# A change to a kernel

A Trainium2 kernel in raw Bass. Each change is traced through the code before it is run; then its result is given, and at the end why.

## The reference

~~~python
import numpy as np
import jax
import jax.numpy as jnp
def _softmax(x, axis=-1):
    return jax.nn.softmax(x, axis=axis)
def _gelu(x):
    return jax.nn.gelu(x, approximate=True)
def _silu(x):
    return jax.nn.silu(x)
def _sigmoid(x):
    return jax.nn.sigmoid(x)
def _layernorm(x, axis=-1, eps=1e-05):
    m = jnp.mean(x, axis=axis, keepdims=True)
    v = jnp.var(x, axis=axis, keepdims=True)
    return (x - m) / jnp.sqrt(v + eps)
def _scatter_add(tgt, idx, src, axis=0):
    return tgt.at[idx].add(src)
def _segment_sum(src, seg, n):
    return jax.ops.segment_sum(src, seg, n)
kernel_name = 'mk_gnn_ffn_d1_gnn_r8_c888c3'
def setup_inputs(seed: int=0):
    np.random.seed(seed)
    _w = jnp.asarray
    def _rec_inputs():
        import jax
        import jax.numpy as jnp
        _gk = jax.random.key(seed)
        x = -0.0002117 + 1 * jax.random.normal(jax.random.fold_in(_gk, 1), (6250, 256), jnp.float32)
        src = jax.random.randint(jax.random.fold_in(_gk, 2), (100000,), 0, 6250, jnp.int32)
        dst = jnp.minimum((6250 * jax.random.uniform(jax.random.fold_in(_gk, 3), (100000,)) ** 2.0).astype(jnp.int32), 49999)
        _o = jnp.argsort(dst, stable=True)
        src = src[_o]
        dst = dst[_o]
        return (x, src, dst)
    x, src, dst = _rec_inputs()
    def _L0_gnn_setup():
        import jax, jax.numpy as jnp
        import numpy as np
        N_NODES = 12500
        N_EDGES = 40000
        D_MODEL = 256
        D_Q = D_MODEL // 16
        key = jax.random.key(seed)
        k1, k2, k3, k4 = jax.random.split(key, 4)
        Xe = jax.random.normal(k1, (N_NODES, D_MODEL), dtype=jnp.float32)
        src = jax.random.randint(k2, (N_EDGES,), 0, N_NODES, dtype=jnp.int64)
        dst = jax.random.randint(k3, (N_EDGES,), 0, N_NODES, dtype=jnp.int64)
        W_dis = jax.random.normal(k4, (D_Q, D_MODEL), dtype=jnp.float32) * (1.0 / np.sqrt(D_MODEL))
        return {'Xe': Xe, 'src': src, 'dst': dst, 'W_dis': W_dis}
    _L0_gnn_all = _L0_gnn_setup()
    _L0_gnn_in = {k: v for k, v in _L0_gnn_all.items() if k in ('W_dis',)}
    del _L0_gnn_all
    def _L0_ffn_setup():
        import jax, jax.numpy as jnp
        import numpy as np
        BN_EPS = 0.001
        def _bn(h, g, b, m, v):
            return g * (h - m) * jax.lax.rsqrt(v + BN_EPS) + b
        key = jax.random.key(seed)
        ks = jax.random.split(key, 8)
        B, F, Df = (256, 64, 256)
        E, H, D = (8, 256, 256)
        s1 = 1.0 / np.sqrt(Df)
        s2 = 1.0 / np.sqrt(H)
        return {'x': jax.random.normal(ks[0], (B, F, Df), jnp.float32), 'Wr': jax.random.normal(ks[1], (Df, E), jnp.float32) * s1, 'br': jnp.zeros((E,), jnp.float32), 'W1': jax.random.normal(ks[2], (E, Df, H), jnp.float32) * s1, 'b1': jnp.zeros((E, H), jnp.float32), 'g1': jnp.ones((E, H), jnp.float32), 'be1': jnp.zeros((E, H), jnp.float32), 'm1': jnp.zeros((E, H), jnp.float32), 'v1': jnp.ones((E, H), jnp.float32), 'W2': jax.random.normal(ks[3], (E, H, H), jnp.float32) * s2, 'b2': jnp.zeros((E, H), jnp.float32), 'g2': jnp.ones((E, H), jnp.float32), 'be2': jnp.zeros((E, H), jnp.float32), 'm2': jnp.zeros((E, H), jnp.float32), 'v2': jnp.ones((E, H), jnp.float32), 'Wo': jax.random.normal(ks[4], (E, H, D), jnp.float32) * s2, 'bo': jnp.zeros((E, D), jnp.float32)}
    _L0_ffn_all = _L0_ffn_setup()
    _L0_ffn_in = {k: v for k, v in _L0_ffn_all.items() if k in ('Wr', 'br', 'W1', 'b1', 'g1', 'be1', 'm1', 'v1', 'W2', 'b2', 'g2', 'be2', 'm2', 'v2', 'Wo', 'bo')}
    del _L0_ffn_all
    return {'x': x, 'src': src, 'dst': dst, 'L0_gnn_W_dis': _L0_gnn_in['W_dis'], 'L0_ffn_Wr': _L0_ffn_in['Wr'], 'L0_ffn_br': _L0_ffn_in['br'], 'L0_ffn_W1': _L0_ffn_in['W1'], 'L0_ffn_b1': _L0_ffn_in['b1'], 'L0_ffn_g1': _L0_ffn_in['g1'], 'L0_ffn_be1': _L0_ffn_in['be1'], 'L0_ffn_m1': _L0_ffn_in['m1'], 'L0_ffn_v1': _L0_ffn_in['v1'], 'L0_ffn_W2': _L0_ffn_in['W2'], 'L0_ffn_b2': _L0_ffn_in['b2'], 'L0_ffn_g2': _L0_ffn_in['g2'], 'L0_ffn_be2': _L0_ffn_in['be2'], 'L0_ffn_m2': _L0_ffn_in['m2'], 'L0_ffn_v2': _L0_ffn_in['v2'], 'L0_ffn_Wo': _L0_ffn_in['Wo'], 'L0_ffn_bo': _L0_ffn_in['bo']}
def reference(x, src, dst, L0_gnn_W_dis, L0_ffn_Wr, L0_ffn_br, L0_ffn_W1, L0_ffn_b1, L0_ffn_g1, L0_ffn_be1, L0_ffn_m1, L0_ffn_v1, L0_ffn_W2, L0_ffn_b2, L0_ffn_g2, L0_ffn_be2, L0_ffn_m2, L0_ffn_v2, L0_ffn_Wo, L0_ffn_bo):
    import jax
    import jax.numpy as jnp
    def _L0_gnn_ref(Xe, src, dst, W_dis):
        import jax, jax.numpy as jnp
        import numpy as np
        N_NODES = 12500
        N_EDGES = 40000
        D_MODEL = 256
        D_Q = D_MODEL // 16
        n_nodes = Xe.shape[0]
        q = Xe @ W_dis.T * 0.25
        E = jnp.sum(q[src] * q[dst], axis=-1)
        aij = jax.nn.relu(E)
        rij = jax.nn.relu(-E)
        A_sum = jax.ops.segment_sum(aij, dst, num_segments=n_nodes)
        R_sum = jax.ops.segment_sum(rij, dst, num_segments=n_nodes)
        XeA_sum = jax.ops.segment_sum(Xe[src] * aij[:, None], dst, num_segments=n_nodes)
        denom = A_sum + R_sum + 0.01
        Xe_trans = (XeA_sum + Xe * R_sum[:, None]) / denom[:, None]
        return Xe_trans
    def _L0_ffn_ref(x, Wr, br, W1, b1, g1, be1, m1, v1, W2, b2, g2, be2, m2, v2, Wo, bo):
        import jax, jax.numpy as jnp
        import numpy as np
        BN_EPS = 0.001
        def _bn(h, g, b, m, v):
            return g * (h - m) * jax.lax.rsqrt(v + BN_EPS) + b
        feat = jnp.mean(x, axis=0)
        w = jax.nn.softmax(feat @ Wr + br, axis=-1)
        h = jnp.einsum('bfd,edh->bfeh', x, W1) + b1
        h = jax.nn.relu(_bn(h, g1, be1, m1, v1))
        h = jnp.einsum('bfeh,ehk->bfek', h, W2) + b2
        h = jax.nn.relu(_bn(h, g2, be2, m2, v2))
        y = jnp.einsum('bfeh,ehd->bfed', h, Wo) + bo
        return jnp.einsum('bfed,fe->bfd', y, w)
    x = x + _L0_gnn_ref(_layernorm(x, axis=-1), src, dst, L0_gnn_W_dis)
    x = x + _L0_ffn_ref(_layernorm(x, axis=-1)[None], L0_ffn_Wr, L0_ffn_br, L0_ffn_W1, L0_ffn_b1, L0_ffn_g1, L0_ffn_be1, L0_ffn_m1, L0_ffn_v1, L0_ffn_W2, L0_ffn_b2, L0_ffn_g2, L0_ffn_be2, L0_ffn_m2, L0_ffn_v2, L0_ffn_Wo, L0_ffn_bo)[0]
    return x
_drawn_inputs = setup_inputs
def setup_inputs(seed=0):
    import zlib
    import numpy as np
    out = dict(_drawn_inputs(seed))
    spreads = {'L0_ffn_br': (0.0, 0.36),
     'L0_ffn_b1': (0.0, 0.481),
     'L0_ffn_g1': (1.0, 0.2),
     'L0_ffn_be1': (0.0, 0.491),
     'L0_ffn_m1': (0.0, 0.479),
     'L0_ffn_v1': (1.0, 0.6),
     'L0_ffn_b2': (0.0, 0.343),
     'L0_ffn_g2': (1.0, 0.2),
     'L0_ffn_be2': (0.0, 0.359),
     'L0_ffn_m2': (0.0, 0.354),
     'L0_ffn_v2': (1.0, 0.6),
     'L0_ffn_bo': (0.0, 0.1)}
    factors = {}
    for name, (base, spread) in spreads.items():
        noise = np.random.default_rng([zlib.crc32(name.encode()), seed]).standard_normal(out[name].shape)
        drawn = base * np.exp(spread * noise) if base else spread * noise
        out[name] = jnp.asarray(drawn.astype(out[name].dtype))
    for name, factor in factors.items():
        out[name] = (out[name] * factor).astype(out[name].dtype)
    return out
~~~

## The kernel

This version passes the check below. Parts that the changes do not touch are left out, as marked.

~~~python
from contextlib import ExitStack
import concourse.bass as bass
from concourse import mybir
from concourse.alu_op_type import AluOpType as ALU
ACT = mybir.ActivationFunctionType
AX = mybir.AxisListType
F32 = mybir.dt.float32
F32R = mybir.dt.float32r
BF16 = mybir.dt.bfloat16
I32 = mybir.dt.int32
DVE_ENGINE = mybir.EngineType.DVE
PE_ENGINE = mybir.EngineType.PE
P = 128
def graph_mixture(nc, x, src, dst, w_dis, wr, br, bn1, bn2, w1, w2, wo, bo, out):
    N, D = x.shape
    E = src.shape[0]
    Q = w_dis.shape[0]
    NE = wr.shape[1]
    KC = D // P
    NB = -(-N // P)
    TAIL = N - (NB - 1) * P
# ... lines 22 to 27 left out
    UN = 2
    STEPS = -(-(NT + NB - 1) // (SB * UN)) * SB * UN
    NBATCH = STEPS // SB
    SH = STEPS // 2
    ROW = D + Q
    MW = D + 2
    LN_EPS, BN_EPS, DEN_EPS = 1e-5, 1e-3, 0.01
    PAD = float(1 << 20)
    GB = 3
    NG = -(-NB // GB)
# ... lines 38 to 44 stand in the diff
    table_ap, rows_ap, gates_ap = xn_table.ap(), dst_rows.ap(), gate_rows.ap()
    top, graph = ExitStack(), ExitStack()
    with top:
        def sem(name):
            return top.enter_context(nc.semaphore(name))
        def sb(ctx, name, shape, dt):
            return ctx.enter_context(nc.sbuf_tensor(name, shape, dt, side="right" if ctx is graph else "left"))
        bank = [top.enter_context(nc.psum_tensor(f"bank{i}", [P, 512], F32)) for i in range(8)]
        wh = sb(top, "wh", [P, 3 * NE, KC * D], F32R)
        wl = sb(top, "wl", [P, 3 * NE, KC * D], F32R)
# ... lines 55 to 59 left out
        bo_sb = sb(top, "bo_sb", [NE, D], F32)
# ... lines 61 to 63 left out
        q_parts = sb(graph, "q_parts", [P, NB * 3 * Q], BF16)
        at = sb(graph, "at", [P, NBATCH, SB], I32)
# ... lines 66 to 69 left out
        with ExitStack() as pa:
            x_tile = sb(pa, "x_tile", [P, 2, LC, D], F32)
            xnq = sb(pa, "xnq", [P, 2, LC, ROW], F32)
            raw2 = sb(pa, "raw2", [P, 2, KC * D], F32)
            late = xnq[:].rearrange("p a b r -> p (a b r)")[:, 2 * LC * ROW - 4 * KC * D:]
            raw = [raw2[:, 0, :], raw2[:, 1, :]] + [late[:, n * KC * D:(n + 1) * KC * D] for n in range(4)]
            assert 4 * KC * D <= LC * ROW
# ... lines 77 to 101 left out
            wd_in = sb(pa, "wd_in", [Q, D], F32)
            wd_t = sb(pa, "wd_t", [P, KC, Q], F32)
            par_in = [t[0:2 * NE, n, :].bitcast(F32) for t in (dst_i, src_i) for n in range(5)]
            par = sb(pa, "par", [P, 10, 2 * NE], F32)
            xt = sb(pa, "xt", [P, 2, KC * P], F32)
            stats = sb(pa, "stats", [P, LC, 6], F32)
            mv = sb(pa, "mv", [P, LC, 2], F32)
            var = sb(pa, "var", [P, LC], F32)
            sd = sb(pa, "sd", [P, LC], F32)
            rstd = sb(pa, "rstd", [P, LC], F32)
            qr = sb(pa, "qr", [P, LC * Q], F32)
            qr2 = sb(pa, "qr2", [P, LC * Q], F32)
# ... lines 114 to 127 left out
            table_out, xnq_free = [sem("table_out0"), sem("table_out1")], sem("xnq_free")
            def chunks(eng, body):
                with eng.Fori(0, CH // 2) as it:
                    body(it * 2, LC, 0)
                    body(it * 2 + 1, LC, 1)
                body(CH, 1, 0)
            block = pa.enter_context(nc.Block())
            @block.sync
            def _(sp):
                sp.wait_ge(cleared, 2)
                for a, t in ((dst, dst_i), (src, src_i)):
                    sp.dma_start(t[:, 0:TC - 1, :], a[0:FULL * P].rearrange("(c p e) -> p c e", p=P, e=P)).then_inc(edges_in, 16)
                    sp.dma_start(t[0:LAST, TC - 1, :], a[FULL * P:(NT - 1) * P].rearrange("(p e) -> p e", e=P)).then_inc(edges_in, 16)
                    sp.dma_start(t[LAST:LAST + 1, TC - 1, 0:ETAIL], a[(NT - 1) * P:E].rearrange("(p e) -> p e", p=1)).then_inc(edges_in, 16)
                sp.dma_start(wd_in[:], w_dis).then_inc(small_in, 16)
                sp.dma_start(wr_sb[:], wr.rearrange("(k p) e -> p k e", p=P)).then_inc(small_in, 16)
                sp.dma_start(br_sb[:], br.partition_broadcast(P)).then_inc(small_in, 16)
                sp.dma_start(bo_sb[:], bo).then_inc(small_in, 16)
                def load_x(c, par):
                    sp.dma_start(x_tile[:, par], x[bass.ds(c * (LC * P), LC * P), :].rearrange("(b p) d -> p b d", p=P)).then_inc(x_in[par], 16)
                def load_w(n):
                    if n >= RB:
                        sp.wait_ge(lo_done, n - RB + 1)
                    sp.dma_start(raw[n % RB].rearrange("p (k h) -> p k h", k=KC),
# ... lines 152 to 155 left out
                sp.wait_ge(n_ready, 1)
                for n, a in enumerate((*bn1, *bn2)):
                    sp.dma_start(par_in[n], a.rearrange("e (m p) -> (e m) p", p=P)).then_inc(small_in, 16)
# ... lines 159 to 161 left out
                with sp.Fori(1, CH // 2) as it:
                    for par_ in range(2):
                        sp.wait_ge(xn_ready, it * 2 + par_ - 1)
                        load_x(it * 2 + par_, par_)
                sp.wait_ge(tail_cleared, 1)
                sp.dma_start(x_tile[0:TAIL, 0, 0, :], x[(NB - 1) * P:N, :]).then_inc(x_in[0], 16)
                sp.wait_ge(rowt_copied, TC)
                flat = rows_ap.rearrange("k (s e) -> (k s) e", e=P)
                whole = STEPS // P
                sp.dma_start(flat[0:whole * P, :].rearrange("(c p) e -> p c e", p=P), rows_sb[:, 0:whole, :]).then_inc(rows_out, 16)
                sp.dma_start(flat[whole * P:STEPS, :], rows_sb[0:STEPS - whole * P, whole, :]).then_inc(rows_out, 16)
                sp.wait_ge(rows_out, 32)
            @block.gpsimd
            def _(pool):
# ... lines 176 to 186 left out
                               allow_small_or_imprecise_dtypes=True).then_inc(consts, 1)
                nc.gpsimd.iota(iota[:], pattern=[[1, P]], base=0, channel_multiplier=0,
                               allow_small_or_imprecise_dtypes=True).then_inc(consts, 1)
                nc.gpsimd.iota(lane[:], pattern=[[0, 1]], base=0, channel_multiplier=1,
                               allow_small_or_imprecise_dtypes=True).then_inc(consts, 1)
                for n in range(3 * NE):
# ... lines 193 to 205 stand in the diff
                    act.wait_ge(raw_in[n % RB], 16 * (n // RB + 1))
                    nc.scalar.copy(wh[:, n, :], raw[n % RB]).then_inc(hi_done, 1)
                def deviations(c):
                    act.wait_ge(var_ready, c + 1)
                    nc.scalar.activation(sd[:], var[:], ACT.Sqrt).then_inc(sd_ready, 1)
                def body(c, nb, par_):
                    for j in range(nb):
                        act.wait_ge(xt_done, c * LC + j + 1)
                        nc.scalar.copy(xt[:, j % 2, :], bank[j % 2][:, 0:KC * P]).then_inc(xt_copied, 1)
                        if j == LC - 4:
                            deviations(c + 1)
                    act.wait_ge(q_done, c * LC + nb)
                    nc.scalar.mul(xnq[:, par_, 0:nb, D:ROW], bank[2][:, 0:nb * Q].rearrange("p (b q) -> p b q", q=Q), 0.25).then_inc(q_copied, 1)
# ... lines 219 to 221 left out
                chunks(act, body)
            @block.tensor
            def _(pe):
# ... lines 225 to 229 left out
                for c in range(TC):
                    pe.wait_ge(sel_ready, c + 1)
                    for n, lhs in enumerate((src_f[:, c, :], dst_f[:, c, :], t_fs[:, c:c + 1].broadcast_to([P, P]))):
                        for h in range(2):
                            mm = nc.tensor.matmul(bank[2 * n + h][:, 0:SH], lhs, sels[c % 2][:, h * SH:(h + 1) * SH],
# ... lines 235 to 249 left out
                def body(c, nb, par_):
                    pe.wait_ge(xn_ready, c + 1)
                    for j in range(nb + 1):
                        if j < nb:
                            if j >= 2:
                                pe.wait_ge(xt_copied, c * LC + j - 1)
                            for k in range(KC):
                                mm = nc.tensor.transpose(bank[j % 2][:, k * P:(k + 1) * P], xnq[:, par_, j, k * P:(k + 1) * P], ident[:])
                            mm.then_inc(xt_done, 1)
                        if j >= 1:
                            pe.wait_ge(xt_copied, c * LC + j)
                            for k in range(KC):
                                mm = nc.tensor.matmul(bank[2][:, (j - 1) * Q:j * Q], xt[:, (j - 1) % 2, k * P:(k + 1) * P], wd_t[:, k, :],
                                                      start=(k == 0), stop=(k == KC - 1))
                            mm.then_inc(q_done, 1)
                chunks(pe, body)
            @block.vector
            def _(dve):
# ... lines 268 to 314 left out
                def norm(c, nb, par_):
                    dve.wait_ge(x_in[par_], (c - par_) * 8 + 16)
                    for j in range(nb):
                        last = V.bn_stats(stats[:, j, :], x_tile[:, par_, j, :])
                    link_c(last)
                    V.memset(scan[:, 0:1], 0.0)
                    for j in range(nb):
                        last = V.bn_aggr(mv[:, j, :], stats[:, j, :])
                    link_c(last)
                    V.tensor_scalar(var[:, 0:nb], mv[:, 0:nb, 1], LN_EPS, None, ALU.add).then_inc(var_ready, 1)
                    dve.wait_ge(sd_ready, c + 1)
                    link_c(V.reciprocal(rstd[:, 0:nb], sd[:, 0:nb]))
                    dve.wait_ge(xnq_free, c + 1)
                    for j in range(nb):
                        last = V.tensor_scalar(xnq[:, par_, j, 0:D], x_tile[:, par_, j, :], mv[:, j, 0:1], rstd[:, j:j + 1], ALU.subtract, ALU.mult)
                    last.then_inc(xn_ready, 1)
                def split_q(c, nb, par_):
                    dve.wait_ge(q_copied, c + 1)
                    qv = xnq[:, par_, 0:nb, D:ROW]
                    qp = q_parts[:, bass.ds(c * (LC * 3 * Q), nb * 3 * Q)].rearrange("p (b t q) -> p b t q", t=3, q=Q)
# ... lines 335 to 343 left out
                    assert here[1] % per == 0, here
                here[0] = base
                norm(0, LC, 0)
# ... lines 347 to 351 left out
                for h in range(2):
                    cols = slice(h * SH, (h + 1) * SH)
                    V.tensor_copy(srcv[:, cols], bank[0 + h][:, 0:SH])
                    V.scalar_tensor_tensor(out=dstv[:, cols], in0=iota_s[:, cols], scalar=-float(P), in1=bank[2 + h][:, 0:SH],
                                           op0=ALU.mult, op1=ALU.add)
                    link(V.tensor_tensor(below[:, cols], iota_s[:, cols], bank[4 + h][:, 0:SH], ALU.add))
                V.tensor_scalar(atall[0:1, :], below[0:1, :], float(NB - 1), float(MW), ALU.min, ALU.mult)
                V.tensor_scalar(atall[32:33, :], below[32:33, :], float(NB - 1), float(3 * Q), ALU.min, ALU.mult)
# ... lines 360 to 371 left out
                with dve.Fori(0, CH // 2 - 1) as it:
                    here[0], here[1] = it * (2 * per) + base, 0
                    norm(it * 2 + 1, LC, 1)
                    split_q(it * 2, LC, 0)
                    norm(it * 2 + 2, LC, 0)
                    split_q(it * 2 + 1, LC, 1)
# ... lines 378 to 398 left out
        with ExitStack() as pb:
# ... lines 400 to 422 left out
            def _(sp):
                with sp.Fori(0, ITERS) as it:
                    for u in range(UN):
                        k = it * UN + u
                        sp.wait_ge(qd_done, k + 1)
# ... lines 428 to 430 left out
            def _(pool):
                with pool.Fori(0, ITERS) as it:
                    for u in range(UN):
# ... lines 434 to 436 left out
                        for s in range(SB):
                            pool.indirect_dma_start(out=rowsv[:, u, s, :], out_offset=None, in_=table_ap,
                                                    in_offset=bass.IndirectOffsetOnAxis(ap=index[:, u, s:s + 1], axis=0)).then_inc(gathered[u], 16)
# ... lines 440 to 451 left out
                def body(k, n, u, after):
                    pe.wait_ge(hot_ready, k + 1)
                    for s in range(SB):
                        if s == 4 and after >= 2:
                            q_of_destinations(k + 2, u)
                        pe.wait_ge(msg_ready, n + (s + 1))
                        pe.wait_ge(added, n + (s + 1))
                        nc.tensor.matmul(bank[s % 4][:, 0:MW], hot[:, u, s, :], msg[:, u, s, :],
                                         start=True, stop=True).then_inc(product, 1)
# ... lines 461 to 465 left out
            def _(act):
                def indices(k, u):
                    nc.scalar.copy(index[:, u, :], src_step[:, bass.ds(k, 1), :].rearrange("p k s -> p (k s)")).then_inc(index_ready, 1)
                def body(k, n, u, after):
                    act.wait_ge(weights_ready, k + 1 + UN)
                    act.wait_ge(gathered[u], (k - u) * (16 * SB // UN) + 16 * SB)
                    for s in range(SB):
                        nc.scalar.activation(msg[:, u, s, 0:D], rowsv[:, u, s, 0:D], ACT.Copy,
                                             scale=msg[:, u, s, D:D + 1]).then_inc(msg_ready, 1)
                    if after >= 2:
                        act.wait_ge(msg_ready, n + SB)
                        indices(k + 2, u)
                indices(0, 0)
                indices(1, 1)
                nc.scalar.activation(acc[:].rearrange("p (b m) -> p b m", m=MW), iota[:, 0:1].unsqueeze(2).broadcast_to([P, NB, MW]),
# ... lines 481 to 483 left out
            def _(dve):
# ... lines 485 to 490 left out
                def front(k, u):
# ... lines 492 to 499 left out
                    link(V.tensor_tensor(qq.rearrange("p s (t q) -> p s t q", t=3),
                                         bank[6 + u][:, 0:SB * 3 * Q].rearrange("p (s t q) -> p s t q", s=SB, t=3),
                                         rowsv[:, u, :, D:ROW].unsqueeze(2).broadcast_to([P, SB, 3, Q]), ALU.mult))
                    link(V.tensor_reduce(e_sc[:, u, :], qq, AX.X, ALU.add))
                    V.tensor_scalar(msg[:, u, :, D], e_sc[:, u, :], 0.0, None, ALU.max)
                    V.tensor_scalar(msg[:, u, :, D + 1], e_sc[:, u, :], -1.0, 0.0, ALU.mult, ALU.max).then_inc(weights_ready, 1)
                def one_hot(k, u):
                    V.tensor_tensor(hot[:, u], iota[:].unsqueeze(1).broadcast_to([P, SB, P]),
                                    dst_step[:, bass.ds(k, 1), :].rearrange("p k s -> p (k s)").unsqueeze(2).broadcast_to([P, SB, P]),
                                    ALU.is_equal).then_inc(hot_ready, 1)
                def body(k, n, u, after):
                    if after >= 1:
                        front(k + 1, 1 - u)
                        if after >= 2:
                            one_hot_t(k + 2, u)
                        one_hot(k + 1, 1 - u)
                    _, at = nc.values_load_multi_w_load_instructions(
                        acc_at[:, bass.ds(k, 1), :].rearrange("p k s -> p (k s)"), engines=(DVE_ENGINE,), min_val=0,
                        max_val=(NB - 1) * MW, skip_runtime_bounds_check_because="the block was clamped to NB - 1")
                    for s in range(SB):
                        dve.wait_ge(product, n + (s + 1))
                        a = acc[:, bass.ds(at[s], MW)]
                        dve.wait_ge(added, n + (s + 4))
                        V.tensor_tensor(a, a, bank[s % 4][:, 0:MW], ALU.add).then_inc(added, 1)
# ... lines 524 to 529 left out
        with ExitStack() as pg:
            BG = 7
            assert NB % BG == 0
# ... lines 533 to 543 left out
            NGB = NB // BG
            LG = 3 + 2 * NGB
            def tiles(eng, body, before=None):
                value = eng.value_load(many[0:1, 0:1], min_val=0, max_val=1)
                with eng.If(value > 0):
                    if before:
                        before()
                    with eng.Fori(0, NT - 1) as t:
# ... lines 552 to 555 left out
            def _(pool):
                def body(t, ne):
                    pool.wait_ge(g_used, t + 1)
                    pool.sem_inc(g_turn, 1)
                    for a, c in ((src, src_c), (dst, dst_c)):
                        pool.dma_start(c[0:ne, :], a[bass.ds(t * P, ne)].rearrange("(p e) -> p e", e=1)).then_inc(g_idx, 16)
                    pool.wait_ge(g_idx, 32 * t + 32)
                    pool.sem_inc(g_turn, 1)
                    for c, rows_ in ((src_c, rows_s), (dst_c, rows_d)):
                        pool.indirect_dma_start(out=rows_[0:ne, :], out_offset=None, in_=table_ap,
                                                in_offset=bass.IndirectOffsetOnAxis(ap=c[0:ne, :], axis=0)).then_inc(g_rows, 16)
# ... lines 567 to 569 left out
                def body(t, ne):
                    for c in range(NGB):
                        pe.wait_ge(g_hot, t * NGB + c + 1)
                        for j in range(BG):
                            mm = nc.tensor.matmul(bank[j][:, 0:MW], hot_g[0:ne, j, :], msg_g[0:ne, :], start=True, stop=True)
                        mm.then_inc(g_mm, 1)
                tiles(pe, body)
            @block.vector
            def _(dve):
                V = nc.vector
                dve.sem_inc(g_used, 1)
                def body(t, ne):
# ... lines 582 to 588 left out
                    link(V.tensor_tensor(prod_g[0:ne, :], rows_s[0:ne, D:ROW], rows_d[0:ne, D:ROW], ALU.mult))
                    link(V.tensor_reduce(e_g[0:ne, :], prod_g[0:ne, :], AX.X, ALU.add))
                    V.tensor_scalar(msg_g[0:ne, D:D + 1], e_g[0:ne, :], 0.0, None, ALU.max)
                    link(V.tensor_scalar(msg_g[0:ne, D + 1:MW], e_g[0:ne, :], -1.0, 0.0, ALU.mult, ALU.max))
                    link(V.tensor_scalar(msg_g[0:ne, 0:D], rows_s[0:ne, 0:D], msg_g[0:ne, D:D + 1], None, ALU.mult))
# ... lines 594 to 605 left out
                    assert n[0] == LG, (n[0], LG)
# ... lines 607 to 611 left out
        with ExitStack() as pc:
            xg = sb(pc, "xg", [P, GB, D], F32)
            xng = sb(pc, "xng", [P, GB, D], F32)
            xt_f = sb(pc, "xt_f", [P, KC, TOK], F32)
            xh = sb(pc, "xh", [P, 2, KC, TOK], F32R)
            xl = sb(pc, "xl", [P, 2, KC, TOK], F32R)
            h_f = sb(pc, "h_f", [P, 2, 2, TOK], F32)
            h_hi = sb(pc, "h_hi", [P, 2, 2, KC, TOK], F32R)
            h_lo = sb(pc, "h_lo", [P, 2, 2, KC, TOK], F32R)
            NW = 4
            gate_bc = sb(pc, "gate_bc", [P, NW, TOK], F32)
            gate_t = sb(pc, "gate_t", [NE, 2, TOK], F32)
            y_t = xt_f
            lg = sb(pc, "lg", [P, GB, NE], F32)
            lmax = sb(pc, "lmax", [P, GB], F32)
            lexp = gate = lg
            st3 = sb(pc, "st3", [P, GB, 6], F32)
            mv3 = sb(pc, "mv3", [P, GB, 2], F32)
            var3 = sb(pc, "var3", [P, GB], F32)
            sd3 = sb(pc, "sd3", [P, GB], F32)
            rs3 = sb(pc, "rs3", [P, GB], F32)
            c_in, c_var, c_sd, c_xhat, c_xt, c_xtf = (sem(n) for n in ("c_in", "c_var", "c_sd", "c_xhat", "c_xt", "c_xtf"))
            c_split, c_lg, c_sub, c_exp, c_gate = (sem(n) for n in ("c_split", "c_lg", "c_sub", "c_exp", "c_gate"))
            c_gt, c_gtf, c_gout = (sem(n) for n in ("c_gt", "c_gtf", "c_gout"))
            c_bc = [sem(f"c_bc{n}") for n in range(NW)]
            mm_1, mm_2, mm_3 = sem("mm_1"), sem("mm_2"), sem("mm_3")
            relu_1, relu_2, split_1, split_2 = sem("relu_1"), sem("relu_2"), sem("split_1"), sem("split_2")
            turn, c_y, c_yt, c_fin, c_out, dve_c = sem("turn"), sem("c_y"), sem("c_yt"), sem("c_fin"), sem("c_out"), sem("dve_c")
            accv = acc[:].rearrange("p (b w) -> p b w", w=MW)
            C2 = 2 * NW
# ... lines 642 to 649 stand in the diff
                body(0, GB, 0, 0, GB)
# ... lines 651 to 659 stand in the diff
                if e >= by:
                    return (g, e - by, nb, par) if nb else None
                return (g - 1, e - by + NE, prev, 1 - par) if prev else None
            def finish_at(nb, prev, e):
                return prev and e == (FIN if nb else 1)
            block = pc.enter_context(nc.Block())
# ... lines 666 to 677 stand in the diff
                    if nxt:
                        sp.wait_ge(c_xt, g + 1)
                        load(g + 1, nxt, 1 - par)
                    sp.wait_ge(c_gout, 16 * (g + 1))
                    sp.sem_inc(turn, 1)
# ... lines 683 to 708 stand in the diff
                M = nc.tensor.matmul
                pe.sem_inc(mm_3, 2)
                pe.sem_inc(c_yt, 1)
                def turn(g, nb, par):
                    pe.wait_ge(c_xhat, g + 1)
                    pe.wait_ge(c_fin, g + 1)
                    for k in range(KC):
                        for j in range(nb):
                            mm = nc.tensor.transpose(bank[6 + k][:, j * P:(j + 1) * P], xg[:, j, k * P:(k + 1) * P], ident[:])
# ... lines 718 to 730 left out
                def three(out_, n, k, m, hi, lo, first, last):
                    a, b = wh[:, n, k * D + m * P:k * D + (m + 1) * P], wl[:, n, k * D + m * P:k * D + (m + 1) * P]
                    M(out_, a, hi, start=first, stop=False)
# ... lines 734 to 752 left out
                def layer_3(g, e, nb, par):
                    T = nb * P
                    if e == 0:
                        pe.wait_ge(c_gtf, g + 1)
                        pe.wait_ge(c_y, 2 * g + 2)
                        for m in range(KC):
                            M(bank[4 + m][:, 0:T], bo_sb[:, m * P:(m + 1) * P], gate_t[:, par, 0:T], start=True, stop=False)
# ... lines 760 to 774 left out
                def body(g, nb, par, prev, nxt):
                    for e in slots(nb):
                        for by, layer in enumerate((layer_1, layer_2, layer_3)):
                            it_is = back(g, nb, par, prev, e, by)
                            if it_is:
                                layer(*it_is)
                        if finish_at(nb, prev, e):
                            turn_back(g - 1, prev, nb)
                        if nxt and e == 4:
                            turn(g + 1, nxt, 1 - par)
                        if nxt and e == 5:
                            logits(g + 1, nxt, 1 - par)
                        if nxt and e == 7:
                            turn_gates(g + 1, nxt, 1 - par)
                def first(g, nb, par):
                    turn(g, nb, par)
                    logits(g, nb, par)
                    turn_gates(g, nb, par)
                groups(pe, first, body)
            @block.scalar
            def _(act):
# ... lines 796 to 799 left out
                def norm(g, nb, par):
                    act.wait_ge(c_var, g + 1)
                    A(sd3[:, 0:nb], var3[:, 0:nb], ACT.Sqrt).then_inc(c_sd, 1)
# ... lines 803 to 809 left out
                def gates(g, nb, par):
                    act.wait_ge(c_gt, g + 1)
                    if not (isinstance(g, int) and g == 0):
                        act.wait_ge(c_gout, 16 * g)
                    nc.scalar.copy(gate_t[:, par, 0:nb * P], bank[7][0:NE, 0:nb * P]).then_inc(c_gtf, 1)
# ... lines 815 to 826 left out
                def body(g, nb, par, prev, nxt):
                    for e in slots(nb):
                        if nb:
                            relu(0, g, e, nb, mm_1, relu_1, split_1, 0)
                        before = back(g, nb, par, prev, e, 1)
                        if before:
                            relu(1, *before[:3], mm_2, relu_2, split_2, C2 - 2)
                        if prev and e == 1:
                            results(g - 1, prev)
                        if nxt and e == 2:
                            norm(g + 1, nxt, 1 - par)
                        if nxt and e == 4:
                            turned(g + 1, nxt, 1 - par)
                        if nxt and e == 6:
                            exps(g + 1, nxt, 1 - par)
                        if nxt and e == 7:
                            gates(g + 1, nxt, 1 - par)
                def first(g, nb, par):
                    norm(g, nb, par)
                    turned(g, nb, par)
                    exps(g, nb, par)
                    gates(g, nb, par)
                groups(act, first, body)
            @block.vector
            def _(dve):
# ... lines 852 to 861 left out
                a_sum, r_sum = accv[:, :, D], accv[:, :, D + 1]
                link(V.tensor_tensor(a_sum, a_sum, r_sum, ALU.add))
                link(V.tensor_scalar(a_sum, a_sum, DEN_EPS, None, ALU.add))
                link(V.reciprocal(a_sum, a_sum))
                link(V.tensor_tensor(r_sum, r_sum, a_sum, ALU.mult))
                def residual(g, nb, par, stage):
# ... lines 868 to 874 stand in the diff
                    if stage == 1:
                        for j in range(nb):
                            last = V.scalar_tensor_tensor(out=a[j], in0=xng[:, j, :], scalar=column(j, D + 1), in1=a[j], op0=ALU.mult, op1=ALU.add)
                        link(last)
                        V.memset(var3[:, 0:1], 0.0)
                    if stage == 2:
# ... lines 881 to 888 left out
                def norm(g, nb, par):
                    dve.wait_ge(c_sd, g + 1)
                    link(V.reciprocal(rs3[:, 0:nb], sd3[:, 0:nb]))
                    for j in range(nb):
                        last = V.tensor_scalar(xg[:, j, :], accv[:, at_block(g, j), 0:D].rearrange("p b d -> p (b d)"),
                                               mv3[:, j, 0:1], rs3[:, j:j + 1], ALU.subtract, ALU.mult)
                    last.then_inc(c_xhat, 1)
                def split_x(g, nb, par):
                    dve.wait_ge(c_xtf, 2 * (g + 1))
                    T = nb * P
                    link(V.tensor_copy(xh[:, par, :, 0:T], xt_f[:, :, 0:T]))
                    V.tensor_tensor(xl[:, par, :, 0:T], xt_f[:, :, 0:T], xh[:, par, :, 0:T].bitcast(F32), ALU.subtract).then_inc(c_split, 1)
                def softmax_1(g, nb, par):
                    dve.wait_ge(c_lg, g + 1)
                    l = lg[:, 0:nb, :]
                    link(V.tensor_tensor(l, bank[6][:, 0:nb * NE].rearrange("p (b e) -> p b e", e=NE),
                                         br_sb[:].unsqueeze(1).broadcast_to([P, nb, NE]), ALU.add))
                    link(V.tensor_reduce(lmax[:, 0:nb], l, AX.X, ALU.max))
                    V.tensor_tensor(l, l, lmax[:, 0:nb].unsqueeze(2).broadcast_to([P, nb, NE]), ALU.subtract).then_inc(c_sub, 1)
                def softmax_2(g, nb, par):
                    dve.wait_ge(c_exp, g + 1)
                    link(V.tensor_reduce(lmax[:, 0:nb], lexp[:, 0:nb, :], AX.X, ALU.add))
                    link(V.reciprocal(lmax[:, 0:nb], lmax[:, 0:nb]))
                    V.tensor_tensor(gate[:, 0:nb, :], lexp[:, 0:nb, :], lmax[:, 0:nb].unsqueeze(2).broadcast_to([P, nb, NE]), ALU.mult).then_inc(c_gate, 1)
# ... lines 913 to 919 left out
                def split_relu_2(g, e, nb):
                    T = nb * P
                    for m in range(2):
                        dve.wait_ge(relu_2, g * 16 + e * 2 + m + 3)
                        if m == 0:
                            dve.wait_ge(c_bc[e % NW], (g * 2 + e // NW + 1) * 16)
                            dve.wait_ge(mm_3, g * NE + e + 1)
                        link(V.tensor_tensor(h_f[:, 1, m, 0:T], h_f[:, 1, m, 0:T], gate_bc[:, e % NW, 0:T], ALU.mult))
# ... lines 928 to 930 left out
                def finish(g, nb):
                    dve.wait_ge(c_yt, g + 2)
                    for j in range(nb):
                        a = accv[:, at_block(g, j), 0:D].rearrange("p b d -> p (b d)")
                        last = V.tensor_tensor(a, a, bank[6 + j // 2][:, j % 2 * D:(j % 2 + 1) * D], ALU.add)
                    last.then_inc(c_fin, 1)
                def body(g, nb, par, prev, nxt):
                    for e in slots(nb):
                        if nb:
                            split_relu_1(g, e, nb)
                        if nxt and e == 7:
                            softmax_2(g + 1, nxt, 1 - par)
                        before = back(g, nb, par, prev, e, 1)
                        if before:
                            split_relu_2(*before[:3])
                        if finish_at(nb, prev, e):
                            finish(g - 1, prev)
                        if nxt and e < 3:
                            residual(g + 1, nxt, 1 - par, e)
                        if nxt and e == 3:
                            norm(g + 1, nxt, 1 - par)
                        if nxt and e == 5:
                            split_x(g + 1, nxt, 1 - par)
                        if nxt and e == 6:
                            softmax_1(g + 1, nxt, 1 - par)
                for stage in range(3):
                    residual(0, GB, 0, stage)
                norm(0, GB, 0)
                split_x(0, GB, 0)
                softmax_1(0, GB, 0)
                softmax_2(0, GB, 0)
                LINKS = 4 + 1 + 1 + 2 + 2 + 2 * NE + 4 * NE
                body(0, GB, 0, 0, GB)
                ahead = base[1]
                with dve.Fori(0, ITC) as it:
                    base[0], base[1] = it * (2 * LINKS) + ahead, 0
                    body(it * 2 + 1, GB, 1, GB, GB)
# ... lines 968 to 976 stand in the diff
def kernel(**inputs):
    import numpy as np
    import concourse.bacc as bacc
    from concourse import mybir as mb
    from concourse.bass_utils import run_bass_kernel_spmd
    nc = bacc.Bacc("TRN2", target_bir_lowering=False, num_devices=1)
# ... lines 983 to 992 left out
~~~

## The check

Each version is built for the chip and then run in the instruction-level simulator with its race detector on. The run must end, and the outputs must be finite and agree with the reference within bounds. A version can fail by a data race, a semaphore race, a deadlock, NaN or inf, wrong values, a read of memory that it has not written, or a refusal by the build. The simulator fills memory that was never written with NaN and refuses most reads of bytes that still belong to an earlier tile. The race detector takes semaphore waits and drains, with what follows from them, as order. Queue order serves between TensorE's matmuls and transposes, except in the row-tile case below; on another engine it does not order a compute instruction's write after an earlier compute instruction's read, whatever the distance. It also counts as data races, when nothing orders them, two engines on one PSUM bank and 32-partition quadrant, reads included; two matmuls from different row tiles of one tiling mode into one bank and quadrant; and two Pool instructions in which different Q7 cores both read or both write the same 16 partitions, the cores being counted from each operand's start partition. A wait on an engine's compute instruction covers its earlier compute instructions. Most reads of SBUF or PSUM bytes last written under another tensor's name are refused, padding included.

## Change 1, to the kernel above

~~~diff
--- before.py
+++ after.py
@@ -38,7 +38,7 @@
     TOK = GB * P
     LC = 8
     CH = (NB - 1) // LC
-    assert SH <= 512 and NB - (NG - 1) * GB == 1 and (NB - 1) % (2 * LC) == 0
+    assert SH <= 512 and NB - (NG - 2) * GB == 4 and (NB - 1) % (2 * LC) == 0
     xn_table = nc.dram_tensor("xn_table", [NB * P, ROW], F32)
     dst_rows = nc.dram_tensor("dst_rows", [NBATCH, SB * P], BF16)
     gate_rows = nc.dram_tensor("gate_rows", [NE, NB * P + 2 * P], F32)
@@ -193,13 +193,23 @@
                     pool.wait_ge(hi_done, n + 1)
                     nc.gpsimd.tensor_tensor(out=wl[:, n, :], in0=raw[n % RB], in1=wh[:, n, :].bitcast(F32),
                                             op=ALU.subtract).then_inc(lo_done, 1)
-                def body(c, nb, par_):
+                def rows_out_(c, nb, par_):
                     pool.wait_ge(q_copied, c + 1)
                     pool.dma_start(table_ap[bass.ds(c * (LC * P), nb * P), :].rearrange("(b p) r -> p b r", p=P),
                                    xnq[:, par_, 0:nb, :]).then_inc(table_out[par_], 16)
+                def left(c, par_):
                     pool.wait_ge(table_out[par_], (c - par_) * 8 + 16)
                     pool.sem_inc(xnq_free, 1)
-                chunks(pool, body)
+                rows_out_(0, LC, 0)
+                with pool.Fori(0, CH // 2 - 1) as it:
+                    for par_ in range(2):
+                        rows_out_(it * 2 + 1 + par_, LC, 1 - par_)
+                        left(it * 2 + par_, par_)
+                rows_out_(CH - 1, LC, 1)
+                left(CH - 2, 0)
+                rows_out_(CH, 1, 0)
+                pool.wait_ge(table_out[1], CH // 2 * 16)
+                pool.wait_ge(table_out[0], (CH // 2 + 1) * 16)
             @block.scalar
             def _(act):
                 for n in range(3 * NE):
@@ -642,8 +652,14 @@
             ITC = (NG - 3) // 2
             assert NG == 2 * ITC + 3
             FIN = 3
+            def start(g):
+                return NB - 2 if is_last(g) else g * GB
             def at_block(g, j):
-                return bass.ds(g * GB + j, 1)
+                return bass.ds(start(g) + j, 1)
+            def tokens(g, nb):
+                return bass.ds(start(g) * P, nb * P)
+            def is_last(g):
+                return isinstance(g, int) and g == NG - 1
             def groups(eng, first, body):
                 if first is not None:
                     first(0, GB, 0)
@@ -651,9 +667,9 @@
                 with eng.Fori(0, ITC) as it:
                     body(it * 2 + 1, GB, 1, GB, GB)
                     body(it * 2 + 2, GB, 0, GB, GB)
-                body(NG - 2, GB, 1, GB, 1)
-                body(NG - 1, 1, 0, GB, 0)
-                body(NG, 0, 1, 1, 0)
+                body(NG - 2, 2, 1, GB, 2)
+                body(NG - 1, 2, 0, 2, 0)
+                body(NG, 0, 1, 2, 0)
             def slots(nb):
                 return range(NE if nb else 2)
             def back(g, nb, par, prev, e, by):
@@ -666,12 +682,13 @@
             @block.sync
             def _(sp):
                 def load(g, nb, par):
-                    rows_g = bass.ds(g * TOK, nb * P)
+                    rows_g = tokens(g, nb)
                     sp.dma_start(xng[:, 0:nb, :], table_ap[rows_g, 0:D].rearrange("(b p) d -> p b d", p=P)).then_inc(c_in, 16)
-                    if nb == GB:
-                        sp.dma_start(xg[:], x[rows_g, :].rearrange("(b p) d -> p b d", p=P)).then_inc(c_in, 16)
+                    if is_last(g):
+                        sp.dma_start(xg[:, 0, :], x[(NB - 2) * P:(NB - 1) * P, :]).then_inc(c_in, 16)
+                        sp.dma_start(xg[0:TAIL, 1, :], x[(NB - 1) * P:N, :]).then_inc(c_in, 16)
                     else:
-                        sp.dma_start(xg[0:TAIL, 0, :], x[(NB - 1) * P:N, :]).then_inc(c_in, 16)
+                        sp.dma_start(xg[:, 0:nb, :], x[rows_g, :].rearrange("(b p) d -> p b d", p=P)).then_inc(c_in, 16)
                 def body(g, nb, par, prev, nxt):
                     if nb == 0:
                         return
@@ -683,26 +700,27 @@
                     for e in range(NE):
                         sp.wait_ge(split_2, g * 16 + 2 * e + 2)
                         sp.sem_inc(turn, 1)
-                        sp.dma_start(gate_bc[:, e % NW, 0:nb * P], gates_ap[e:e + 1, bass.ds(g * TOK, nb * P)].rearrange("a n -> (a n)").partition_broadcast(P)
+                        sp.dma_start(gate_bc[:, e % NW, 0:nb * P], gates_ap[e:e + 1, tokens(g, nb)].rearrange("a n -> (a n)").partition_broadcast(P)
                                      ).then_inc(c_bc[e % NW], 16)
                 groups(sp, load, body)
             @block.gpsimd
             def _(pool):
                 def gates_out(g, nb, par):
                     pool.wait_ge(c_gtf, g + 1)
-                    pool.dma_start(gates_ap[:, bass.ds(g * TOK, nb * P)], gate_t[:, par, 0:nb * P]).then_inc(c_gout, 16)
+                    pool.dma_start(gates_ap[:, tokens(g, nb)], gate_t[:, par, 0:nb * P]).then_inc(c_gout, 16)
                 def body(g, nb, par, prev, nxt):
                     if prev:
                         pool.wait_ge(c_fin, g + 2)
-                        if prev == GB:
-                            pool.dma_start(out[bass.ds((g - 1) * TOK, TOK), :].rearrange("(b p) d -> p b d", p=P),
-                                           accv[:, bass.ds((g - 1) * GB, GB), 0:D]).then_inc(c_out, 16)
+                        if is_last(g - 1):
+                            pool.dma_start(out[(NB - 2) * P:(NB - 1) * P, :], accv[:, NB - 2, 0:D]).then_inc(c_out, 16)
+                            pool.dma_start(out[(NB - 1) * P:N, :], accv[0:TAIL, NB - 1, 0:D]).then_inc(c_out, 16)
                         else:
-                            pool.dma_start(out[(NB - 1) * P:N, :], accv[0:TAIL, NB - 1, 0:D]).then_inc(c_out, 16)
+                            pool.dma_start(out[tokens(g - 1, prev), :].rearrange("(b p) d -> p b d", p=P),
+                                           accv[:, bass.ds(start(g - 1), prev), 0:D]).then_inc(c_out, 16)
                     if nxt:
                         gates_out(g + 1, nxt, 1 - par)
                 groups(pool, gates_out, body)
-                pool.wait_ge(c_out, 16 * NG)
+                pool.wait_ge(c_out, 16 * (NG + 1))
                 pool.wait_ge(c_gout, 16 * NG)
             @block.tensor
             def _(pe):
@@ -868,7 +886,7 @@
                     a = [accv[:, at_block(g, j), 0:D].rearrange("p b d -> p (b d)") for j in range(nb)]
                     column = lambda j, c: accv[:, at_block(g, j), c:c + 1].rearrange("p b d -> p (b d)")
                     if stage == 0:
-                        dve.wait_ge(c_in, 32 * (g + 1))
+                        dve.wait_ge(c_in, 32 * (g + 1) + (16 if is_last(g) else 0))
                         for j in range(nb):
                             last = V.scalar_tensor_tensor(out=a[j], in0=a[j], scalar=column(j, D), in1=xg[:, j, :], op0=ALU.mult, op1=ALU.add)
                         link(last)
@@ -968,9 +986,9 @@
                     body(it * 2 + 2, GB, 0, GB, GB)
                     assert base[1] == 2 * LINKS, base[1]
                 base[0], base[1] = ahead + ITC * 2 * LINKS, 0
-                body(NG - 2, GB, 1, GB, 1)
-                body(NG - 1, 1, 0, GB, 0)
-                body(NG, 0, 1, 1, 0)
+                body(NG - 2, 2, 1, GB, 2)
+                body(NG - 1, 2, 0, 2, 0)
+                body(NG, 0, 1, 2, 0)
 _BN1 = ["L0_ffn_b1", "L0_ffn_g1", "L0_ffn_be1", "L0_ffn_m1", "L0_ffn_v1"]
 _BN2 = ["L0_ffn_b2", "L0_ffn_g2", "L0_ffn_be2", "L0_ffn_m2", "L0_ffn_v2"]
 _INS = ["x", "src", "dst", "L0_gnn_W_dis", "L0_ffn_Wr", "L0_ffn_br", *_BN1, *_BN2, "L0_ffn_W1", "L0_ffn_W2", "L0_ffn_Wo", "L0_ffn_bo"]
~~~

### Trace

1. Hunks in order.
   - The assert becomes `NB - (NG - 2) * GB == 4`.
   - In phase A, Pool's `chunks(pool, body)` becomes a delayed schedule of `rows_out_` and `left`, touching `table_out`, `xnq_free`, `q_copied` and `xnq`.
   - In phase C, `start`, `tokens` and `is_last` are added, `at_block` now uses `start(g)`, and the last bodies become `(NG-2, 2, 1, GB, 2)`, `(NG-1, 2, 0, 2, 0)` and `(NG, 0, 1, 2, 0)`.
   - `load` splits the last x load in two on `c_in`. The `gate_bc` loads and `gates_out` use `tokens`.
   - The output stores split the last group on `c_out`, whose final count becomes `16 * (NG + 1)`.
   - `residual` adds 16 to its `c_in` wait for the last group.
   - The vector engine's closing bodies take the new sizes.

2. Sizes: N = 6250, NB = 49, TAIL = 6250 - 6144 = 106, NG = 17, ITC = 7, CH = 6. The new assert gives 49 - 45 = 4, and (49 - 1) % 16 = 0. The build passes it.

3. Phase A on Pool. The order is rows 0; it=0: rows 1, left 0, rows 2, left 1; it=1: rows 3, left 2, rows 4, left 3; then rows 5, left 4, rows 6. The parities are 0 for even chunks and 1 for odd chunks, as `1 - par_` and `par_` give.

4. Can this starve the vector engine? `norm(c)` waits `xnq_free >= c + 1`, and reusing its buffer needs chunk c-2 stored. The initial increments are in left-out lines. The old schedule gave one increment per chunk against the same wait. For chunk 2 to be stored, `norm(2)` needs 3: two initial increments plus left 0, which Pool issues before rows 2. Chunk 5 needs left 0 to left 3, all issued before rows 5. Chunk 6 needs left 4, issued before rows 6. The number of increments needed by each norm has not moved, and none is queued behind a store that depends on it. No cycle follows.

5. Can two stores share a count on `table_out`? Left 0 waits `table_out[0] >= 16` with only chunk 0 issued on it. Left 2 waits 32 while chunk 4 is not issued. Left 1 and left 3 wait 16 and 32 on the other semaphore, with chunks 1 and 3 its latest. Every wait needs the full count of everything issued so far. The final waits are 3 * 16 = 48 for chunks 1, 3, 5 and 4 * 16 = 64 for chunks 0, 2, 4, 6. Both are complete, so the table is in DRAM before the phase ends.

6. The `c_in` totals: groups 0 to 15 add 32 each, or 512, and group 16 adds 48, so 560. The wait for g = 16 is 32 * 17 + 16 = 560. For g = 15 it is 512, and load 16 is held behind `c_xt`. These agree.

7. The `c_out` count: groups 0 to 15 store once and group 16 twice, giving 18 * 16 = 288 = 16 * (17 + 1). Stores of `accv[:, NB - 2, 0:D]` and `accv[0:TAIL, NB - 1, 0:D]` match 128 and 106 rows.

8. Does `xg[106:128, 1, :]` hold unwritten bytes in group 16? Earlier groups loaded and normalised `xg` slot 1 on all 128 partitions under the same name. The bytes are written, and those rows are not stored.

9. Which blocks does each group own now? `start(g)` is g * 3 below 16 and 47 for 16. Main bodies: groups 0 to 14 cover 0 to 44, group 15 with nb = 2 covers 45 and 46, group 16 covers 47 and 48. The main bodies cover 49 blocks once.

10. Preparation is separate, done one group ahead with `nxt`. First trip: body(0, GB, 0, 0, GB) prepares group 1 with three blocks. Loop it = 0 prepares 2 and 3. The last trip, it = 6, runs body(13) and `body(it * 2 + 2, GB, 0, GB, GB)`, which is g = 14 with `nxt` = GB. It prepares group 15 with three blocks, not two. The loop lines are unchanged on every engine, in `groups` and in the vector block.

11. Does preparing an extra block matter? Most of its results are in scratch and would be ignored with nb = 2. `residual`, however, works in place: `V.scalar_tensor_tensor(out=a[j], in0=a[j], scalar=column(j, D), in1=xg[:, j, :], op0=ALU.mult, op1=ALU.add)`, with `a[j]` in `accv`. For g = 15, j = 0, 1, 2 this reaches blocks 45, 46 and 47. Stage 1 then adds `xng * column(D+1)` in place.

12. Next, body(15, 2, 1, GB, 2) calls `residual(16, 2, 0, e)` for e = 0, 1, 2. `is_last(16)` is true since g is the Python int 16, so `at_block(16, 0)` is block 47 again. Its accumulator, already s/denom + x + xn*R/denom, is multiplied by 1/denom a second time and gets x and the R term added again. Nothing printed restores block 47 in between. `column(j, D)` remains the reciprocal, so it acts twice.

13. How large is the effect? A node near 6016 has about eight incoming edges, so its denom is near 1 to 2, and as little as 0.01 for a node with none. The resulting error is at least of the order of x for 128 rows, 6016 to 6143, and their layer norm and experts start from it. It stays finite, since 1/denom is at most 100.

14. Do the same overlaps race before that? `gates_out(15, 3)` writes gate columns of blocks 45 to 47 and `gates_out(16, 2)` writes 47 and 48. The second waits `c_gtf >= 17`, whose copy on the scalar engine first waits `c_gout >= 256`, which the first store completes. Both residuals of block 47 run on the vector engine, each ending in `link`. Group 15's store takes only blocks 45 and 46. No unordered pair appears. The waits are per group, and the printed ones do not depend on nb.

15. For bank use with nb = 2, `finish` reads `bank[6 + j // 2]`, only bank 6, at 2 * 256 columns; T = 256 fits. The left-out result and transpose lines take nb as their argument already.

16. Weighing: the phase A counts and the phase C semaphores close. The fault certain on every schedule is the double residual of block 47, which the loop's last trip prepares as part of group 15. The forecast is a run that ends with finite but wrong rows.

Verdict before the run: it gives wrong values (chance of passing: 4 in 100).

### Result

The version gave wrong values.

~~~text
output 0 (6250, 256): relative error 1.404e-01 (under 2e-2 is asked for); farthest at (6137, 66): 23.300048828125 for 6.247181415557861
~~~

## Trying a fix

Steps 10 to 12 found this: the loop prepares group 15 with three blocks, then group 16 repeats `residual` on block 47. The message's row 6137 lies in that block, rows 6016 to 6143; its 23.300048828125 stands against the reference's 6.247181415557861.

~~~diff
--- before.py
+++ after.py
@@ -650,6 +650,6 @@
             accv = acc[:].rearrange("p (b w) -> p b w", w=MW)
             C2 = 2 * NW
-            ITC = (NG - 3) // 2
-            assert NG == 2 * ITC + 3
+            ITC = (NG - 5) // 2
+            assert NG == 2 * ITC + 5
             FIN = 3
             def start(g):
@@ -668,4 +668,6 @@
                     body(it * 2 + 1, GB, 1, GB, GB)
                     body(it * 2 + 2, GB, 0, GB, GB)
+                body(NG - 4, GB, 1, GB, GB)
+                body(NG - 3, GB, 0, GB, 2)
                 body(NG - 2, 2, 1, GB, 2)
                 body(NG - 1, 2, 0, 2, 0)
@@ -987,4 +989,6 @@
                     assert base[1] == 2 * LINKS, base[1]
                 base[0], base[1] = ahead + ITC * 2 * LINKS, 0
+                body(NG - 4, GB, 1, GB, GB)
+                body(NG - 3, GB, 0, GB, 2)
                 body(NG - 2, 2, 1, GB, 2)
                 body(NG - 1, 2, 0, 2, 0)
~~~

With `ITC` at 6 the loop covers groups 1 to 12, and groups 13 and 14 follow unrolled on every engine. Group 14 now prepares two blocks, so block 47 belongs to group 16 alone. The group order, parities and counts stay, and `base` resumes after six trips. The risk is a left-out line that uses `ITC`, or a second wrong value that block 47 hid; neither seems likely. Chance of passing: 90 in 100.

The patched version passed the check.

The run confirms that the peeled bodies remove the double preparation and that the phase A schedule and the split stores pass beside them; it was not run on a chip. This cures the fault: the 2 + 2 split stays, and no wait is added. It gives up one loop trip, written out as two bodies. Both printed places that list the bodies, `groups` and the vector block, are mended. The forecast guessed that left-out lines do not use `ITC`.

## Why change 1 failed

In this pipeline the body of group g prepares group g + 1 in place, so the `nxt` of one body must be the `nb` of the following one. Before the change both were `GB` for group 15 and 1 for group 16, and `at_block` at `g * GB + j` kept the two apart. The code's arithmetic decides the case. It would give the same wrong rows on a chip (not run).

The trace in hindsight. Steps 10 to 12 decided it, and they hold.

Step 4 took "two initial increments" of `xnq_free` from left-out lines. With one, `left(0, 0)` would sit behind a store of chunk 1 that could never start, so the completed run settles that doubt. Step 13 gives "near 1 to 2" for denom without working. The printed scales bear it out: q entries of spread about 0.25 give a mean |E| of about 0.2 per edge, so about 1.6 over eight edges. Step 14's claim that both residuals end in `link` is printed only for stages 0 and 1.

To carry over. When group sizes change in a software pipeline that prepares group g + 1 inside body g, compare the size that each body passes as `nxt` with the size that the following body uses, above all from the loop's last trip to the first peeled body. Where the sizes differ, check whether the preparation updates in place a block that another group also prepares.
